# A change to a kernel

A Trainium2 kernel in raw Bass. Each change is traced through the code before it is run; then its result is given, and at the end why.

## The inputs

From the reference program:

~~~python
kernel_name = 'mk_gnn_resnorm_d4_gnn_r16_e4ee1d'
~~~

The reference program's inputs, by name, type and shape:

~~~text
x: float32 [6250, 64]
src: int32 [200000]
dst: int32 [200000]
edge_attr_16: float32 [200000, 16]
edge_attr_8: float32 [200000, 8]
edge_weight: float32 [200000]
L0_gnn_W_rad1: float32 [8, 64]
L0_gnn_b_rad1: float32 [64]
L0_gnn_W_rad2: float32 [64, 64]
L0_gnn_b_rad2: float32 [64]
L0_gnn_W_sph1: float32 [16, 64]
L0_gnn_b_sph1: float32 [64]
L0_gnn_W_sph2: float32 [64, 64]
L0_gnn_b_sph2: float32 [64]
L0_gnn_Wq: float32 [64, 64]
L0_gnn_Wk: float32 [64, 64]
L0_gnn_Wv: float32 [64, 64]
L2_gnn_W1: float32 [32, 68]
L2_gnn_b1: float32 [32]
L2_gnn_W2: float32 [6, 32]
L2_gnn_b2: float32 [6]
L3_gnn_W1: float32 [64, 64]
L3_gnn_b1: float32 [64]
L3_gnn_W2: float32 [64, 64]
L3_gnn_b2: float32 [64]
~~~

## The kernel

This version passes the check below. Parts that the changes do not touch are left out, as marked.

~~~python
import concourse.bass as bass
from concourse import mybir
from contextlib import ExitStack, nullcontext
import numpy as np
F32, BF16, I32, I16, U8 = mybir.dt.float32, mybir.dt.bfloat16, mybir.dt.int32, mybir.dt.int16, mybir.dt.uint8
ALU, ACT, AX = mybir.AluOpType, mybir.ActivationFunctionType, mybir.AxisListType
N_NODES, D = 6250, 64
N_EDGES = 200000
# ... lines 9 to 22 stand in the diff
    made = {}
    def __init__(self, nc):
# ... lines 25 to 41 left out
def by_rows(eng, to, of, landed):
    for rows in (slice(0, MOST), slice(MOST, NL)):
        eng.dma_start(to[rows], of[rows]).then_inc(landed, 16)
ZERO_DMAS = 2 * NB
ZERO_EARLY = 72
ZERO_BY_ACT = 86
def fill_zeros(eng, sorted_rows, zeros, zeroed, begin, end):
# ... lines 49 to 70 stand in the diff
        ps_o = [pb(f"ps_o{u}", [128, 512]) for u in two]
        cols_in, rows_in, tables_in, step = sem("cols_in"), sem("rows_in"), sem("tables_in"), sem("step")
        cols_read, rows_ready, rows_out = sem("cols_read"), sem("rows_ready"), sem("rows_out")
# ... lines 74 to 76 left out
        with nc.Block() as blk:
            @blk.gpsimd
            def _(pool):
                pool.memset(zeros[:], 0.0).then_inc(zeros_made, 1)
            @blk.scalar
            def _(act):
                act.wait_ge(zeros_made, 1)
# ... lines 84 to 106 stand in the diff
                    b, e = groups[i]
                    pe.wait_ge(turned_sb, i + 1)
# ... lines 109 to 128 left out
            def _(dve):
                n = [0]
                def link(ins):
                    n[0] += 1
                    ins.then_inc(step, 1)
                    dve.wait_ge(step, n[0])
# ... lines 135 to 155 left out
                def parts(to, whole):
                    left = rest.rearrange("p (b d) -> p b d", d=whole.shape[2])
                    link(dve.tensor_copy(to[:, :, 0, :], whole))
# ... lines 159 to 165 stand in the diff
                places(1, block_s, True)
                link(dve.tensor_scalar(tbl[:, :, 1], lane, 1.0, None, ALU.add))
                link(dve.tensor_copy(tbl[:, :, 5], node))
                link(dve.tensor_copy(tbl[:, :, 2], weight))
# ... lines 170 to 181 stand in the diff
                dve.scalar_tensor_tensor(key16, block_d, float(NB), block_s, ALU.mult, ALU.add).then_inc(rows_ready, 1)
                dve.wait_ge(rows_ready, 1)
                dve.wait_ge(kept, NB // 2)
                half = NB // 2
# ... lines 186 to 192 stand in the diff
        sb = lambda name, shape, dt: ctx.enter_context(nc.sbuf_tensor(f"sort_{name}", shape, dt))
# ... lines 194 to 234 stand in the diff
        ps_m = [pb(f"ps_m{u}", [128, 512]) for u in two]
        ps_f = pb("ps_f", [128, 512])
        const_in, made = sem("const_in"), sem("made")
        loaded = [sem(f"loaded{u}") for u in two]
# ... lines 239 to 242 left out
        padded, taken = sem.of_pool_dma("padded"), sem("taken")
        H = G // 2
        N_CONST = 16 * 12
# ... lines 246 to 271 stand in the diff
                        sp.wait_ge(rows_read, 2 * it + (u + 1))
# ... lines 273 to 279 stand in the diff
                for u in two:
                    pool.memset(rows[u][:], 0.0)
                pool.memset(one_cols[:], 1.0)
                pool.memset(so_far[:], 0.0)
                pool.memset(count[0][:], 0.0)
                pool.memset(ones[:], 1.0).then_inc(made, 1)
                pool.wait_ge(zeroed, 16 * ZERO_DMAS)
                with pool.Fori(0, NG // 2) as it:
                    for u in two:
                        pool.wait_ge(rows_ready, 2 * it + (u + 1))
                        pool.sem_inc(taken, 1)
                        for j in range(G):
                            pool.indirect_dma_start(
                                out=sorted_rows, out_offset=bass.IndirectOffsetOnAxis(row_at[u][:, j:j + 1], 0),
                                in_=rows[u][:, j, :], in_offset=None,
                                bounds_check=N_SLOTS + SPILL_ROWS - 1, oob_is_err=False).then_inc(stored[u], 16)
                pool.wait_ge(rows_ready, NG + 1)
# ... lines 297 to 303 stand in the diff
                pool.wait_ge(padded, 32)
            @blk.scalar
            def _(act):
                fill_zeros(act, sorted_rows, zeros, zeroed, ZERO_EARLY, ZERO_BY_ACT)
                act.wait_ge(const_in, N_CONST)
                def group(n, first):
                    u = 1 if first == 1 else n[1]
                    n = n[0]
                    for j in range(G):
                        if j in (1, 3):
                            h = j // 2
# ... lines 315 to 321 stand in the diff
                group((0, 0), 0)
                group((1, 1), 1)
# ... lines 324 to 327 left out
            def _(pe):
# ... lines 329 to 332 left out
                def group(n, it, u, first):
                    pe.wait_ge(loaded[u], 64 * it + 64)
# ... lines 335 to 348 stand in the diff
                        nc.tensor.matmul(ps_c[0:NB, 0:NB], hot_d[u][:, j, :], hot_s[u][:, j, :], start=False,
                                         stop=True, skip_group_check=True).then_inc(counted, 1)
# ... lines 351 to 353 left out
                            prefixes(n)
                        if j == H:
# ... lines 356 to 370 stand in the diff
                with pe.Fori(1, NG // 2) as it:
                    for u in two:
# ... lines 373 to 375 left out
            def _(dve):
# ... lines 377 to 380 left out
                def group_hots(g, it, u, first):
                    g_is_0 = isinstance(g, int) and g == 0
                    dve.wait_ge(loaded[u], 64 * it + 64)
                    if not first:
                        dve.wait_ge(mixed, g - 1)
                    dve.tensor_copy(grp[u][:, :, 0:8], tbl[:, bass.ds(g * G, G), :]).then_inc(step, 1)
                    dve.wait_ge(step, 1 if g_is_0 else STEPS * g - (STEPS - 2))
                    dve.scalar_tensor_tensor(grp[u][:, :, 8], grp[u][:, :, 6], float(NB), grp[u][:, :, 7],
# ... lines 389 to 397 stand in the diff
                    ins.then_inc(step, 1)
                    dve.wait_ge(step, value)
                STEPS = 12
                def places(g, it, u, done):
                    at = STEPS * g + 2 if done else STEPS * g + 1
                    k = [0]
                    def nxt(ins):
# ... lines 405 to 417 stand in the diff
                    dve.tensor_scalar(spills[:], rank[:], float(CAP), None, ALU.is_ge).then_inc(flagged, 1)
# ... lines 419 to 430 stand in the diff
                    nxt(dve.tensor_tensor(spill_row[:], spill_ps[:, 0, :], spill_ps[:, 1, :], ALU.subtract))
                    nxt(dve.tensor_tensor(spill_row[:], spill_row[:], upto[:], ALU.add))
                    nxt(dve.scalar_tensor_tensor(spill_row[:], spill_row[:], float(N_SLOTS), slot_row[:],
                                                 ALU.add, ALU.subtract))
                    nxt(dve.tensor_tensor(spill_row[:], spill_row[:], spills[:], ALU.mult))
                    dve.tensor_tensor(row_at[u][:], spill_row[:], slot_row[:], ALU.add).then_inc(rows_ready, 1)
# ... lines 437 to 444 left out
                    places(2 * it, it, 0, 1)
# ... lines 446 to 452 stand in the diff
                dve.tensor_scalar(pad_f[:, 0:1], so_far[:], 1.0 / TE, -0.496, ALU.mult, ALU.add)
# ... lines 454 to 461 stand in the diff
        pb = lambda name, shape: ctx.enter_context(nc.psum_tensor(f"{tag}_{name}", shape, F32))
        sem = ctx.enter_context(Semaphores(nc))
        two = range(2)
# ... lines 465 to 470 left out
        with nc.Block() as blk:
# ... lines 472 to 485 left out
            def _(pe):
                pe.sem_inc(kept, 2)
                with pe.Fori(0, NB // 2) as it:
                    for u in two:
                        pe.wait_ge(staged, 2 * it + (u + 1))
                        pe.sem_inc(taken, 1)
                        nc.tensor.transpose(ps_t[u][0:D, 0:NL], block[u][:], ident[0:NL, 0:NL]).then_inc(turned, 1)
# ... lines 493 to 507 left out
S_LOAD = 2 * Q_LOAD
# ... lines 509 to 513 left out
def build_graph(nc, sorted_rows, q_parts, kv_parts, iota1, ident16, node_sums, w_all, hot_rows, src_rows, counts,
# ... lines 515 to 517 left out
    with ExitStack() as ctx:
        sb = lambda name, shape, dt: ctx.enter_context(nc.sbuf_tensor(f"graph_{name}", shape, dt))
        pb = lambda name, shape, dt=F32: ctx.enter_context(nc.psum_tensor(f"graph_{name}", shape, dt))
        sem = ctx.enter_context(Semaphores(nc))
        two = range(2)
        edges = [sb(f"edges{b}", [128, 2, S_LOAD, ROW], F32) for b in two]
        lanes = [sb(f"lanes{b}", [128, 2, 2, S_LOAD], BF16) for b in two]
# ... lines 525 to 539 left out
        loaded = [sem(f"loaded{b}") for b in two]
# ... lines 541 to 553 left out
        class Quad:
# ... lines 555 to 566 left out
            def rows(self):
# ... lines 568 to 572 left out
            def src(self):
                h = self.load % (QUADS // Q_LOAD)
                return slice(h * S_LOAD, (h + 1) * S_LOAD)
        with nc.Block() as blk:
# ... lines 577 to 684 left out
            def _(pe):
# ... lines 686 to 695 left out
                def count(x):
                    for v in two:
                        if x.it is not None or x.g >= 1:
                            pe.wait_ge(counts_sb, 2 * x.n + (v - 1))
                        for t in two:
                            dst, src = (hot[x.b][:, e, t, x.j, :, v] for e in two)
# ... lines 702 to 755 left out
            def _(dve):
# ... lines 757 to 795 left out
                def message(x):
# ... lines 797 to 799 left out
                    dve.tensor_tensor(parts[x.g % RING][:, :, 0:D].rearrange("p b (a c) -> p b a c", c=8),
                                      ps_kv[x.g % 2][:, :, D:2 * D].rearrange("p b (a c) -> p b a c", c=8),
                                      alpha[:].rearrange("p (b a) -> p b a", b=4).unsqueeze(3)
                                      .to_broadcast([128, 4, 8, 8]), ALU.mult).then_inc(msgs, 1)
# ... lines 804 to 809 left out
                dve.tensor_copy(iota2[:], iota1[:].unsqueeze(2).to_broadcast([128, 128, 2])).then_inc(iota_made, 1)
# ... lines 811 to 835 left out
YB = NB + 1
def spill_messages(nc, io, sorted_rows, qkv_rows, y_rows, y_sb, n_spilled, ident):
    YW = D + 2
    with ExitStack() as ctx:
        sb = lambda name, shape, dt: ctx.enter_context(nc.sbuf_tensor(f"spill_{name}", shape, dt))
        pb = lambda name, shape, dt=F32: ctx.enter_context(nc.psum_tensor(f"spill_{name}", shape, dt))
        sem = ctx.enter_context(Semaphores(nc))
        edges = sb("edges", [TE, ROW], F32)
        before = sb("before", [TE, TE], F32)
        lane_col = sb("lane_col", [TE, 1], F32)
        zeros = sb("zeros", [TE, YB * YW], F32)
        dst_at, src_at, to = sb("dst_at", [TE, 1], I32), sb("src_at", [TE, 1], I32), sb("to", [TE, 1], I32)
        of_dst, of_src = sb("of_dst", [TE, 3 * D], F32), sb("of_src", [TE, 3 * D], F32)
        same, earlier = sb("same", [TE, TE], F32), sb("earlier", [TE, TE], F32)
# ... lines 850 to 854 left out
        const, cleared, loaded, ids = (sem(n) for n in ("const", "cleared", "loaded", "ids"))
        row_ids, matched, summed, ready = (sem(n) for n in ("row_ids", "matched", "summed", "ready"))
        rows, added = sem.of_pool_dma("spill_rows"), sem.of_pool_dma("spill_added")
        step, taken, y_in = sem("step"), sem("taken"), sem("y_in")
# ... lines 859 to 865 stand in the diff
                by_rows(sp, y_rows.rearrange("(p b) c -> p (b c)", b=YB), zeros, const)
                with sp.Fori(0, n) as t:
                    sp.wait_ge(added, 16 * t)
                    sp.sem_inc(taken, 1)
                    sp.dma_start(edges[:], sorted_rows[bass.ds(N_SLOTS + t * TE, TE), :]).then_inc(loaded, 16)
                sp.wait_ge(added, 16 * n)
                sp.sem_inc(taken, 1)
                by_rows(sp, y_sb, y_rows[0:N_NODES, :].rearrange("(p b) c -> p (b c)", b=NB), y_in)
# ... lines 874 to 880 stand in the diff
                    pool.wait_ge(ids, t + 1)
                    pool.sem_inc(taken, 1)
                    pool.indirect_dma_start(out=of_dst[:], out_offset=None, in_=qkv_rows,
                                            in_offset=bass.IndirectOffsetOnAxis(dst_at[:, 0:1], 0)).then_inc(rows, 16)
                    pool.indirect_dma_start(out=of_src[:], out_offset=None, in_=qkv_rows,
                                            in_offset=bass.IndirectOffsetOnAxis(src_at[:, 0:1], 0)).then_inc(rows, 16)
                    pool.wait_ge(ready, t + 1)
                    pool.sem_inc(taken, 1)
                    pool.indirect_dma_start(out=y_rows, out_offset=bass.IndirectOffsetOnAxis(to[:, 0:1], 0),
                                            in_=total[:], in_offset=None, compute_op=ALU.add).then_inc(added, 16)
# ... lines 891 to 897 stand in the diff
                                     ident[0:TE, 0:TE], start=True, stop=True).then_inc(row_ids, 1)
                    pe.wait_ge(matched, t + 1)
# ... lines 900 to 906 stand in the diff
                    def link(ins):
                        k[0] += 1
                        ins.then_inc(step, 1)
                        dve.wait_ge(step, t * 9 + k[0])
                    dve.wait_ge(loaded, 16 * t + 16)
# ... lines 912 to 921 left out
                    dve.wait_ge(rows, 32 * t + 32)
# ... lines 923 to 955 left out
def layer_norm(nc, tag, x, add, scale, tmp, out=None, out_rows=None):
    with ExitStack() as ctx:
        sb = lambda name, shape, dt: ctx.enter_context(nc.sbuf_tensor(f"{tag}_{name}", shape, dt))
# ... lines 959 to 967 left out
                def link(ins):
                    n[0] += 1
                    ins.then_inc(step, 1)
                    dve.wait_ge(step, n[0])
# ... lines 972 to 991 left out
class Chain:
    def __init__(self, eng, sem, k, size):
        self.eng, self.sem, self.k, self.size, self.n = eng, sem, k, size, 0
    def __call__(self, ins):
        self.n += 1
        ins.then_inc(self.sem, 1)
        self.eng.wait_ge(self.sem, self.k * self.size + self.n if self.size else self.n)
# ... lines 999 to 1008 left out
LOADS = ((0, 20), (20, 50))
class Spilled:
    ZB = 3
    def __init__(self, nc, ctx, sem, tag, io, sorted_rows, rows, y_rows, n_pairs, ident, gather, scatter, factor,
                 start_rows=None):
        sb = lambda name, shape, dt: ctx.enter_context(nc.sbuf_tensor(f"{tag}_{name}", shape, dt))
        self.nc, self.io, self.sorted_rows, self.rows, self.y_rows, self.ident = nc, io, sorted_rows, rows, y_rows, ident
        self.n_pairs, self.gather, self.scatter, self.factor = n_pairs, gather, scatter, factor
        self.start_rows = start_rows
        self.edges = sb("edges", [TE, 2, ROW], F32)
        self.before, self.lane_col = sb("before", [TE, TE], F32), sb("lane_col", [TE, 1], F32)
        self.zeros = sb("zeros", [TE, YB // self.ZB * D if start_rows is None else D], F32)
        self.from_at, self.to = sb("from_at", [TE, 2], I32), sb("to", [TE, 2], I32)
        self.of_node = sb("of_node", [TE, 2, D], F32)
        self.same, self.earlier = sb("same", [TE, 2, TE], F32), sb("earlier", [TE, 2, TE], F32)
# ... lines 1024 to 1027 left out
            sem(n) for n in ("const", "cleared", "ids", "row_ids", "matched", "summed", "ready", "spill_step", "taken"))
        self.table = sem("table")
# ... lines 1030 to 1036 stand in the diff
    def write_table(self, eng, xs):
        by_rows(eng, self.rows.rearrange("(p b) d -> p (b d)", b=NB), xs[:].rearrange("p b d -> p (b d)"), self.table)
    def clear(self, pool, first):
        if first:
            pool.memset(self.zeros[:], 0.0).then_inc(self.cleared, 1)
            pool.wait_ge(self.cleared, 1)
        pool.dma_start(self.y_rows.rearrange("(p z b) c -> p z (b c)", z=self.ZB, b=YB // self.ZB),
                       self.zeros[:].unsqueeze(1).to_broadcast([TE, self.ZB, YB // self.ZB * D])).then_inc(self.zeroed, 16)
    def begin(self, pool, y_sb, made):
        pool.memset(self.zeros[:], 0.0).then_inc(self.cleared, 1)
        pool.wait_ge(self.cleared, 1)
        pool.dma_start(self.y_rows[N_NODES:N_NODES + TE, :], self.zeros[:]).then_inc(self.zeroed, 16)
        pool.wait_ge(made, 1)
        for to in (self.y_rows[0:N_NODES, :], self.start_rows):
            pool.dma_start(to.rearrange("(p b) c -> p (b c)", b=NB), y_sb[:].rearrange("p b d -> p (b d)"))\
                .then_inc(self.zeroed, 16)
    def begin_again(self, pool):
        pool.dma_start(self.y_rows[0:N_NODES, :].rearrange("(p b) c -> p (b c)", b=NB),
                       self.start_rows.rearrange("(p b) c -> p (b c)", b=NB)).then_inc(self.zeroed, 16)
    def on_pool(self, pool, k, n, y_sb):
        pool.wait_ge(self.table, 32 * k + 32)
        pool.wait_ge(self.zeroed, 16 * k + (16 if self.start_rows is None else 48))
        with pool.Fori(0, n) as t:
# ... lines 1060 to 1067 left out
            for i in range(2):
                pool.indirect_dma_start(out=self.of_node[:, i, :], out_offset=None, in_=self.rows,
                                        in_offset=bass.IndirectOffsetOnAxis(self.from_at[:, i:i + 1], 0))\
# ... lines 1071 to 1101 left out
            def link(ins):
                i[0] += 1
                ins.then_inc(self.step, 1)
                dve.wait_ge(self.step, m * STEPS + i[0])
# ... lines 1106 to 1143 left out
def spread(nc, tag, n_passes, matrix, gather, scatter, io, sorted_rows, rows, y_rows, n_pairs,
# ... lines 1145 to 1151 left out
    with ExitStack() as ctx:
        sb = lambda name, shape, dt: ctx.enter_context(nc.sbuf_tensor(f"{tag}_{name}", shape, dt))
        pb = lambda name, shape, dt=F32: ctx.enter_context(nc.psum_tensor(f"{tag}_{name}", shape, dt))
        sem = ctx.enter_context(Semaphores(nc))
        two = range(2)
# ... lines 1157 to 1160 left out
        loaded = [[sem(f"mat_loaded{u}{h}") for h in two] for u in two]
# ... lines 1162 to 1264 left out
                    def link(ins):
                        i[0] += 1
                        ins.then_inc(step, 1)
                        dve.wait_ge(step, at + i[0])
# ... lines 1269 to 1309 left out
def smooth(nc, io, sorted_rows, rows, y_rows, n_pairs, ident, ident16, x, out, dinv, xs, parts, y_sb, w_all, hot_rows,
# ... lines 1311 to 1320 left out
    with ExitStack() as ctx:
        sb = lambda name, shape, dt: ctx.enter_context(nc.sbuf_tensor(f"smooth_{name}", shape, dt))
        pb = lambda name, shape, dt=F32: ctx.enter_context(nc.psum_tensor(f"smooth_{name}", shape, dt))
        sem = ctx.enter_context(Semaphores(nc))
        two = range(2)
        hot = [[sb(f"hot{u}{i}", [128, (b - a) // 2, 128, 2], BF16) for i, (a, b) in enumerate(LOADS)] for u in two]
        src = [[sb(f"src{u}{i}", [128, b - a, 128], HOT) for i, (a, b) in enumerate(LOADS)] for u in two]
# ... lines 1328 to 1542 left out
                    def link(ins):
                        i[0] += 1
                        ins.then_inc(step, 1)
                        dve.wait_ge(step, at + i[0])
# ... lines 1547 to 1641 left out
def coefficients(nc, io, x, tmp, coeff):
    P, HD2 = 6, 32
    M = N_NODES * D
    with ExitStack() as ctx:
        sb = lambda name, shape, dt=F32: ctx.enter_context(nc.sbuf_tensor(f"coeff_{name}", shape, dt))
        pb = lambda name, shape: ctx.enter_context(nc.psum_tensor(f"coeff_{name}", shape, F32))
        sem = ctx.enter_context(Semaphores(nc))
        w1, w1t, w2t = sb("w1", [HD2, D + 4]), sb("w1t", [D, HD2]), sb("w2t", [HD2, P])
        b1, b2, ones = sb("b1", [HD2, 1]), sb("b2", [NL, P]), sb("ones", [NL, NL])
        by_feature, whole, mean, sq = sb("by_feature", [NL, D]), sb("whole", [NL, 1]), sb("mean", [NL, 1]), sb("sq", [NL, 1])
        feature_mean, stats, prod = sb("feature_mean", [D, 1]), sb("stats", [HD2, 4]), sb("prod", [HD2, 4])
        h, top, e, total = sb("h", [HD2, 1]), sb("top", [NL, 1]), sb("e", [NL, P]), sb("total", [NL, 1])
        ps_f, ps_m, ps_v, ps_h = (pb(n, [128, 512]) for n in ("ps_f", "ps_m", "ps_v", "ps_h"))
        ps_c = pb("ps_c", [128, 512])
        loaded, step, product, acted, cleared = (sem(n) for n in ("loaded", "step", "product", "acted", "cleared"))
# ... lines 1657 to 1721 left out
        sb = lambda name, shape, dt: ctx.enter_context(nc.sbuf_tensor(f"poly_{name}", shape, dt))
# ... lines 1723 to 1777 left out
def load_layer3(nc, io, w, bias):
    with ExitStack() as ctx:
        loaded = ctx.enter_context(Semaphores(nc))("w3_loaded")
        with nc.Block() as blk:
            @blk.sync
            def _(sp):
                for i in range(2):
                    sp.dma_start(w[i][:], io[f"L3_gnn_W{i + 1}"]).then_inc(loaded, 16)
                    sp.dma_start(bias[i][:], io[f"L3_gnn_b{i + 1}"].rearrange("(a n) -> a n", a=1)
                                 .to_broadcast([NL, D])).then_inc(loaded, 16)
# ... lines 1788 to 1795 stand in the diff
    src_rows = dram("src_rows", [NB, 128, NB, 128], HOT)
    counts = dram("counts", [NB, 128, NB, 128], U8)
    counts_t = dram("counts_t", [NB, 128, NB, 128], U8)
    Semaphores.made = {}
    with ExitStack() as ctx:
        sb = lambda name, shape, dt, c=ctx: c.enter_context(nc.sbuf_tensor(name, shape, dt))
        n_spilled = sb("n_spilled", [TE, 1], I32)
        n_pairs = sb("n_pairs", [TE, 1], I32)
        x = sb("x", [NL, NB, D], F32)
        ident = sb("ident", [128, 128], F32)
        ident16 = sb("ident16", [128, 128], BF16)
        iota1 = sb("iota1", [128, 128], BF16)
# ... lines 1808 to 1824 stand in the diff
            y0_rows = dram("y0_rows", [NL * YB, D + 2], F32)
            y0 = sb("y0", [NL, NB * (D + 2)], F32, graph)
            spill_messages(nc, io, sorted_rows, qkv_rows, y0_rows, y0[:], n_spilled, ident)
# ... lines 1828 to 1839 left out
        rows = dram("rows", [N_NODES, D], F32)
# ... lines 1841 to 1860 left out
def kernel(**inputs):
    import numpy as np
# ... lines 1863 to 1869 stand in the diff
    a["L2_gnn_W1_t"], a["L2_gnn_W2_t"] = (np.ascontiguousarray(a[n].T) for n in ("L2_gnn_W1", "L2_gnn_W2"))
    a["iota"] = np.tile(np.arange(128, dtype=np.float32), (128, 1))
    a["lanes"] = np.arange(128, dtype=np.float32).reshape(128, 1)
# ... lines 1873 to 1876 left out
    io = {n: nc.dram_tensor(f"in_{n}", v.shape, mybir.dt.from_np(v.dtype), kind="ExternalInput").ap()
          for n, v in a.items()}
# ... lines 1879 to 1882 left out
~~~

## The check

Each version is built for the chip and then run in the instruction-level simulator with its race detector on. The run must end, and the outputs must be finite and agree with the reference within bounds. A version can fail by a data race, a semaphore race, a deadlock, NaN or inf, wrong values, a read of memory that it has not written, or a refusal by the build. The simulator fills memory that was never written with NaN and refuses most reads of bytes that still belong to an earlier tile.

## Change 1, to the kernel above

~~~diff
--- before.py
+++ after.py
@@ -9,14 +9,16 @@
 NB = 50
 NL = N_NODES // NB
 TE = 125
-NT = N_EDGES // TE
+ST = 128
 G = 8
+NT = -(-N_EDGES // (ST * 2 * G)) * 2 * G
 NG = NT // G
+N_PADDED = NT * ST
 CAP = 128
 ROW = 70
 DST_LANE, SRC_LANE, W, ONE, DST, SRC = 64, 65, 66, 67, 68, 69
 N_SLOTS = NB * CAP * NB
-SPILL_ROWS = N_EDGES + 384
+SPILL_ROWS = N_PADDED + 384
 HID = 64
 HOT = BF16
 class Semaphores:
@@ -49,22 +51,23 @@
     view = sorted_rows[0:N_SLOTS, :].rearrange("(k b) c -> k (b c)", b=NB // 2)
     for b in range(begin, end):
         eng.dma_start(view[b * CAP:(b + 1) * CAP, :], zeros[:]).then_inc(zeroed, 16)
-def front(nc, io, tbl, key_rows, block_rows, sorted_rows, zeros, zeroed, x, ident, ident16, iota1, w_qkv, qkv, q_parts,
-          kv_parts, qkv_rows, node_sums):
+def front(nc, io, tbl, key_rows, block_rows, sorted_rows, zeros, zeroed, x, ident, ident16, iota1, w_qkv, qkv, q_whole,
+          kv_whole, qkv_rows, node_sums):
     QUAD = 4
     with ExitStack() as ctx:
         sb = lambda name, shape, dt: ctx.enter_context(nc.sbuf_tensor(f"front_{name}", shape, dt))
         pb = lambda name, shape: ctx.enter_context(nc.psum_tensor(f"front_{name}", shape, F32))
         sem = ctx.enter_context(Semaphores(nc))
         two = range(2)
-        under_kv = kv_parts[:].rearrange("p b i d -> p (b i d)").bitcast(F32)
-        under_q = q_parts[:].rearrange("p b i d -> p (b i d)").bitcast(F32)
+        under_kv = kv_whole[:].rearrange("p b i d -> p (b i d)").bitcast(F32)
+        under_q = q_whole[:].rearrange("p b i d -> p (b i d)").bitcast(F32)
         ends = under_kv[:, 0:2 * NT].bitcast(I32).rearrange("p (e t) -> p e t", e=2)
         node, lane, block_d, block_s = (under_kv[:, i * NT:(i + 1) * NT] for i in range(2, 6))
         weight = under_q[:, 0:NT]
         key16 = under_q[:, NT:NT + NT // 2].bitcast(I16)
         block16 = under_q[:, 2 * NT:2 * NT + NT // 2].bitcast(BF16)
         rest = node_sums[:].rearrange("p b c -> p (b c)")[:, 0:NB * D]
+        q_parts, kv_parts = q_whole[0:NL], kv_whole[0:NL]
         iota_f = sb("iota_f", [128, 128], F32)
         xt = [sb(f"xt{u}", [D, QUAD * NL], F32) for u in two]
         ps_t = [pb(f"ps_t{u}", [128, 512]) for u in two]
@@ -84,23 +87,23 @@
                 fill_zeros(act, sorted_rows, zeros, zeroed, 0, ZERO_EARLY)
             @blk.sync
             def _(sp):
-                by_rows(sp, ends[:, 0, :], io["dst_cols"], cols_in)
-                by_rows(sp, ends[:, 1, :], io["src_cols"], cols_in)
-                by_rows(sp, weight, io["weight_cols"], cols_in)
+                sp.dma_start(ends[:, 0, :], io["dst_cols"]).then_inc(cols_in, 16)
+                sp.dma_start(ends[:, 1, :], io["src_cols"]).then_inc(cols_in, 16)
+                sp.dma_start(weight, io["weight_cols"]).then_inc(cols_in, 16)
                 by_rows(sp, x[:], io["x"].rearrange("(p b) d -> p b d", b=NB), tables_in)
                 for i, name in enumerate(("Wq", "Wk", "Wv")):
                     sp.dma_start(w_qkv[:, i * D:(i + 1) * D], io[name]).then_inc(tables_in, 16)
                 sp.dma_start(ident[:], io["ident"]).then_inc(tables_in, 16)
                 sp.dma_start(iota_f[:], io["iota"]).then_inc(tables_in, 16)
                 sp.wait_ge(cols_read, 2)
-                by_rows(sp, ends[:, 0, :], io["dst"].rearrange("(q c) -> q c", q=NL), rows_in)
-                by_rows(sp, ends[:, 1, :], io["src"].rearrange("(q c) -> q c", q=NL), rows_in)
+                sp.dma_start(ends[:, 0, :], io["dst"].rearrange("(q c) -> q c", q=ST)).then_inc(rows_in, 16)
+                sp.dma_start(ends[:, 1, :], io["src"].rearrange("(q c) -> q c", q=ST)).then_inc(rows_in, 16)
                 sp.wait_ge(kept, NB // 2)
                 by_rows(sp, qkv_rows.rearrange("(p b) d -> p (b d)", b=NB), qkv[:].rearrange("p b d -> p (b d)"), rows_out)
                 sp.wait_ge(rows_ready, 1)
-                by_rows(sp, key_rows.rearrange("(q c) -> q c", q=NL), key16, rows_out)
-                by_rows(sp, block_rows.rearrange("(q c) -> q c", q=NL), block16, rows_out)
-                sp.wait_ge(rows_out, 96)
+                sp.dma_start(key_rows.rearrange("(q c) -> q c", q=ST), key16).then_inc(rows_out, 16)
+                sp.dma_start(block_rows.rearrange("(q c) -> q c", q=ST), block16).then_inc(rows_out, 16)
+                sp.wait_ge(rows_out, 64)
             @blk.tensor
             def _(pe):
                 def products(i):
@@ -159,7 +162,7 @@
                     link(dve.tensor_tensor(left, whole, to[:, :, 0, :], ALU.subtract))
                     link(dve.tensor_copy(to[:, :, 1, :], left))
                     link(dve.tensor_tensor(to[:, :, 2, :], left, to[:, :, 1, :], ALU.subtract))
-                dve.wait_ge(cols_in, 96)
+                dve.wait_ge(cols_in, 48)
                 places(0, block_d, True)
                 link(dve.tensor_scalar(tbl[:, :, 0], lane, 1.0, None, ALU.add))
                 link(dve.tensor_copy(tbl[:, :, 4], node))
@@ -170,12 +173,16 @@
                 link(dve.tensor_scalar(tbl[:, :, 3], weight, 0.0, 1.0, ALU.mult, ALU.add))
                 link(dve.tensor_copy(tbl[:, :, 6], block_d))
                 link(dve.tensor_copy(tbl[:, :, 7], block_s))
+                full, part = N_EDGES // ST, N_EDGES % ST
+                for columns in (slice(0, 2), slice(3, 4)):
+                    dve.memset(tbl[part:ST, full:full + 1, columns], 0.0)
+                    link(dve.memset(tbl[:, full + 1:NT, columns], 0.0))
                 dve.wait_ge(tables_in, 112)
                 for i in range(len(groups) + 1):
                     keep(i)
                 dve.tensor_scalar(iota1[:], iota_f[:], 1.0, None, ALU.add)
                 dve.tensor_copy(ident16[:], ident[:])
-                dve.wait_ge(rows_in, 64)
+                dve.wait_ge(rows_in, 32)
                 places(0, block_d, False)
                 places(1, block_s, False)
                 link(dve.tensor_copy(block16, block_d))
@@ -186,7 +193,7 @@
                 for h in two:
                     at = slice(h * half, (h + 1) * half)
                     parts(kv_parts[:, at], qkv[:, at, D:3 * D])
-                dve.wait_ge(rows_out, 96)
+                dve.wait_ge(rows_out, 64)
                 parts(q_parts, qkv[:, :, 0:D])
 def sort_edges(nc, io, tbl, key_rows, block_rows, sorted_rows, zeros, zeroed, n_spilled, n_pairs):
     with ExitStack() as ctx:
@@ -194,41 +201,41 @@
         pb = lambda name, shape: ctx.enter_context(nc.psum_tensor(f"sort_{name}", shape, F32))
         sem = ctx.enter_context(Semaphores(nc))
         two = range(2)
-        iota_blocks = sb("iota_blocks", [TE, NB], F32)
-        tri = sb("tri", [TE, 2, TE], F32)
-        before = sb("before", [TE, 2, TE], BF16)
-        ones = sb("ones", [TE, TE], BF16)
+        iota_blocks = sb("iota_blocks", [ST, NB], F32)
+        tri = sb("tri", [ST, 2, ST], F32)
+        before = sb("before", [ST, 2, ST], BF16)
+        ones = sb("ones", [ST, ST], BF16)
         w1 = sb("w1", [24, 128], F32)
         b1 = sb("b1", [128, 1], F32)
         w2 = sb("w2", [128, D], F32)
-        b2 = sb("b2", [TE, 3, D], F32)
-        key_row = [sb(f"key_row{u}", [TE, G * TE], I16) for u in two]
-        block_row = [sb(f"block_row{u}", [NB, G * TE], BF16) for u in two]
-        attrs = [sb(f"attrs{u}", [24, G * TE], F32) for u in two]
-        grp = [sb(f"grp{u}", [TE, G, 10], F32) for u in two]
-        hot_d = [sb(f"hot_d{u}", [TE, G, NB], BF16) for u in two]
-        hot_s = [sb(f"hot_s{u}", [TE, G, NB], BF16) for u in two]
-        hot_dt = [sb(f"hot_dt{u}", [NB, G * TE], BF16) for u in two]
-        hidden = [sb(f"hidden{u}", [128, G * TE], F32) for u in two]
+        b2 = sb("b2", [ST, 3, D], F32)
+        key_row = [sb(f"key_row{u}", [ST, G * ST], I16) for u in two]
+        block_row = [sb(f"block_row{u}", [NB, G * ST], BF16) for u in two]
+        attrs = [sb(f"attrs{u}", [24, G * ST], F32) for u in two]
+        grp = [sb(f"grp{u}", [ST, G, 10], F32) for u in two]
+        hot_d = [sb(f"hot_d{u}", [ST, G, NB], BF16) for u in two]
+        hot_s = [sb(f"hot_s{u}", [ST, G, NB], BF16) for u in two]
+        hot_dt = [sb(f"hot_dt{u}", [NB, G * ST], BF16) for u in two]
+        hidden = [sb(f"hidden{u}", [128, G * ST], F32) for u in two]
         count = [sb(f"count{u}", [NB, NB], BF16) for u in two]
-        same = sb("same", [TE, G, TE], BF16)
-        picked = sb("picked", [TE, G, NB], F32)
-        rank_in = sb("rank_in", [TE, G], F32)
-        base = sb("base", [TE, G], F32)
-        rank = sb("rank", [TE, G], F32)
-        slot_row = sb("slot_row", [TE, G], F32)
-        spills = sb("spills", [TE, G], BF16)
-        spill_ps = sb("spill_ps", [TE, 2, G], F32)
-        one_cols = sb("one_cols", [TE, G], F32)
-        upto = sb("upto", [TE, G], F32)
-        spill_row = sb("spill_row", [TE, G], F32)
-        so_far = sb("so_far", [TE, 1], F32)
-        biased = sb("biased", [TE, G, D], F32)
-        rows = [sb(f"rows{u}", [TE, G, ROW], F32) for u in two]
-        row_at = [sb(f"row_at{u}", [TE, G], I32) for u in two]
-        pad_f = sb("pad_f", [TE, 2], F32)
-        pad_at = sb("pad_at", [TE, 2], I32)
-        lane_col = sb("lane_col", [TE, 1], F32)
+        same = sb("same", [ST, G, ST], BF16)
+        picked = sb("picked", [ST, G, NB], F32)
+        rank_in = sb("rank_in", [ST, G], F32)
+        base = sb("base", [ST, G], F32)
+        rank = sb("rank", [ST, G], F32)
+        slot_row = sb("slot_row", [ST, G], F32)
+        spills = sb("spills", [ST, G], BF16)
+        spill_ps = sb("spill_ps", [ST, 2, G], F32)
+        one_cols = sb("one_cols", [ST, G], F32)
+        upto = sb("upto", [ST, G], F32)
+        spill_row = sb("spill_row", [ST, G], F32)
+        so_far = sb("so_far", [ST, 1], F32)
+        biased = sb("biased", [ST, G, D], F32)
+        rows = [sb(f"rows{u}", [ST, G, ROW], F32) for u in two]
+        row_at = [sb(f"row_at{u}", [ST, G], I32) for u in two]
+        pad_f = sb("pad_f", [ST, 2], F32)
+        pad_at = sb("pad_at", [ST, 2], I32)
+        lane_col = sb("lane_col", [ST, 1], F32)
         ps_h = [pb(f"ps_h{i}", [128, 512]) for i in two]
         ps_c = pb("ps_c", [128, 512])
         ps_r = [pb(f"ps_r{u}", [128, 512]) for u in two]
@@ -246,26 +253,26 @@
         with nc.Block() as blk:
             @blk.sync
             def _(sp):
-                for dst, src in ((iota_blocks[:], io["iota"][0:TE, 0:NB]), (lane_col[:], io["lanes"][0:TE, :]),
-                                 (tri[:, 0, :], io["tri"][0:TE, 0:TE]), (tri[:, 1, :], io["tri_t"][0:TE, 0:TE]),
+                for dst, src in ((iota_blocks[:], io["iota"][0:ST, 0:NB]), (lane_col[:], io["lanes"][0:ST, :]),
+                                 (tri[:, 0, :], io["tri"][0:ST, 0:ST]), (tri[:, 1, :], io["tri_t"][0:ST, 0:ST]),
                                  (b1[0:HID, :], io["b_sph1"].rearrange("(p a) -> p a", a=1)),
                                  (b1[HID:128, :], io["b_rad1"].rearrange("(p a) -> p a", a=1)),
                                  (w2[0:HID, :], io["W_sph2"]), (w2[HID:128, :], io["W_rad2"]),
-                                 (b2[:, 0, :], io["b_sph2"].rearrange("(a n) -> a n", a=1).to_broadcast([TE, D])),
-                                 (b2[:, 1, :], io["b_rad2"].rearrange("(a n) -> a n", a=1).to_broadcast([TE, D]))):
+                                 (b2[:, 0, :], io["b_sph2"].rearrange("(a n) -> a n", a=1).to_broadcast([ST, D])),
+                                 (b2[:, 1, :], io["b_rad2"].rearrange("(a n) -> a n", a=1).to_broadcast([ST, D]))):
                     sp.dma_start(dst, src).then_inc(const_in, 16)
                 sp.wait_ge(made, 1)
                 sp.dma_start(w1[0:16, 0:HID], io["W_sph1"]).then_inc(const_in, 16)
                 sp.dma_start(w1[16:24, HID:128], io["W_rad1"]).then_inc(const_in, 16)
                 def loads(u, edges):
                     sp.dma_start(key_row[u][:], key_rows[edges].rearrange("(a n) -> a n", a=1)
-                                 .to_broadcast([TE, G * TE])).then_inc(loaded[u], 16)
+                                 .to_broadcast([ST, G * ST])).then_inc(loaded[u], 16)
                     sp.dma_start(block_row[u][:], block_rows[edges].rearrange("(a n) -> a n", a=1)
-                                 .to_broadcast([NB, G * TE])).then_inc(loaded[u], 16)
+                                 .to_broadcast([NB, G * ST])).then_inc(loaded[u], 16)
                     sp.dma_start(attrs[u][0:16, :], io["attr16_t"][:, edges]).then_inc(loaded[u], 16)
                     sp.dma_start(attrs[u][16:24, :], io["attr8_t"][:, edges]).then_inc(loaded[u], 16)
                 for u in two:
-                    loads(u, slice(u * G * TE, (u + 1) * G * TE))
+                    loads(u, slice(u * G * ST, (u + 1) * G * ST))
                 fill_zeros(sp, sorted_rows, zeros, zeroed, ZERO_BY_ACT, ZERO_DMAS)
                 with sp.Fori(0, NG // 2 - 1) as it:
                     for u in two:
@@ -273,7 +280,7 @@
                         sp.sem_inc(taken, 1)
                         sp.wait_ge(hidden_ps, 4 * it + (2 * u + 2))
                         sp.sem_inc(taken, 1)
-                        loads(u, bass.ds((2 * it + (2 + u)) * (G * TE), G * TE))
+                        loads(u, bass.ds((2 * it + (2 + u)) * (G * ST), G * ST))
             @blk.gpsimd
             def _(pool):
                 pool.memset(w1[:], 0.0).then_inc(made, 1)
@@ -297,7 +304,7 @@
                 for i in two:
                     pool.indirect_dma_start(
                         out=sorted_rows, out_offset=bass.IndirectOffsetOnAxis(pad_at[:, i:i + 1], 0),
-                        in_=zeros[0:TE, 0:ROW], in_offset=None,
+                        in_=zeros[0:ST, 0:ROW], in_offset=None,
                         bounds_check=N_SLOTS + SPILL_ROWS - 1, oob_is_err=False).then_inc(padded, 16)
                 for u in two:
                     pool.wait_ge(stored[u], 16 * G * (NG // 2))
@@ -315,7 +322,7 @@
                             act.wait_ge(hidden_ps, 2 * n + (h + 1))
                             if h == 0 and first is None:
                                 act.wait_ge(mixed, n - 1)
-                            act.activation(hidden[u][:, h * H * TE:(h + 1) * H * TE], ps_h[h][:, 0:H * TE],
+                            act.activation(hidden[u][:, h * H * ST:(h + 1) * H * ST], ps_h[h][:, 0:H * ST],
                                            ACT.Silu, bias=b1[:, 0:1]).then_inc(silu, 1)
                         act.wait_ge(counted, n * G + (j + 1))
                         act.activation(count[(j + 1) % 2][:], ps_c[0:NB, 0:NB], ACT.Copy).then_inc(snapped, 1)
@@ -335,14 +342,14 @@
                     def hidden_layer(h):
                         if first != 0:
                             pe.wait_ge(silu, 2 * n + (h - 1))
-                        nc.tensor.matmul(ps_h[h][:, 0:H * TE], w1[:], attrs[u][:, h * H * TE:(h + 1) * H * TE],
+                        nc.tensor.matmul(ps_h[h][:, 0:H * ST], w1[:], attrs[u][:, h * H * ST:(h + 1) * H * ST],
                                          start=True, stop=True).then_inc(hidden_ps, 1)
                     hidden_layer(0)
                     pe.wait_ge(hots, n + 1)
                     for j in range(G):
                         if not (first == 0 and j == 0):
                             pe.wait_ge(snapped, n * G + j)
-                        last = nc.tensor.matmul(ps_r[u][0:TE, j * NB:(j + 1) * NB], hot_dt[u][:, j * TE:(j + 1) * TE],
+                        last = nc.tensor.matmul(ps_r[u][0:ST, j * NB:(j + 1) * NB], hot_dt[u][:, j * ST:(j + 1) * ST],
                                                 count[j % 2][:], start=True, stop=True, skip_group_check=True)
                         if j == G - 1:
                             last.then_inc(based, 1)
@@ -356,15 +363,15 @@
                             pe.wait_ge(silu, 2 * n + 2)
                         if j >= H:
                             for t in (2 * (j - H), 2 * (j - H) + 1):
-                                last = nc.tensor.matmul(ps_m[u][0:TE, t * D:(t + 1) * D],
-                                                        hidden[u][:, t * TE:(t + 1) * TE], w2[:], start=True,
+                                last = nc.tensor.matmul(ps_m[u][0:ST, t * D:(t + 1) * D],
+                                                        hidden[u][:, t * ST:(t + 1) * ST], w2[:], start=True,
                                                         stop=True, skip_group_check=True)
                     last.then_inc(mixed, 1)
                 def prefixes(n):
                     pe.wait_ge(flagged, n)
-                    nc.tensor.matmul(ps_f[0:TE, 0:G], before[:, 1, :], spills[:], start=True, stop=True,
+                    nc.tensor.matmul(ps_f[0:ST, 0:G], before[:, 1, :], spills[:], start=True, stop=True,
                                      skip_group_check=True)
-                    nc.tensor.matmul(ps_f[0:TE, G:2 * G], ones[:], spills[:], start=True, stop=True,
+                    nc.tensor.matmul(ps_f[0:ST, G:2 * G], ones[:], spills[:], start=True, stop=True,
                                      skip_group_check=True).then_inc(prefixed, 1)
                 group(0, 0, 0, 0)
                 group(1, 0, 1, 1)
@@ -389,9 +396,9 @@
                                              ALU.mult, ALU.add)
                     dve.scalar_tensor_tensor(grp[u][:, :, 9], grp[u][:, :, 6], float(NB * CAP), grp[u][:, :, 7],
                                              ALU.mult, ALU.add)
-                    iota3 = iota_blocks[:].unsqueeze(1).to_broadcast([TE, G, NB])
-                    dve.tensor_tensor(hot_d[u][:], iota3, grp[u][:, :, 6:7].to_broadcast([TE, G, NB]), ALU.is_equal)
-                    dve.tensor_tensor(hot_s[u][:], iota3, grp[u][:, :, 7:8].to_broadcast([TE, G, NB]), ALU.is_equal)
+                    iota3 = iota_blocks[:].unsqueeze(1).to_broadcast([ST, G, NB])
+                    dve.tensor_tensor(hot_d[u][:], iota3, grp[u][:, :, 6:7].to_broadcast([ST, G, NB]), ALU.is_equal)
+                    dve.tensor_tensor(hot_s[u][:], iota3, grp[u][:, :, 7:8].to_broadcast([ST, G, NB]), ALU.is_equal)
                     dve.tensor_scalar(hot_dt[u][:], block_row[u][:], lane_col[0:NB, 0:1], None,
                                       ALU.is_equal).then_inc(hots, 1)
                 def link(ins, value):
@@ -405,13 +412,13 @@
                         k[0] += 1
                         link(ins, at + k[0])
                     for j in range(G):
-                        last = dve.scalar_tensor_tensor(same[:, j, :], key_row[u][:, j * TE:(j + 1) * TE],
+                        last = dve.scalar_tensor_tensor(same[:, j, :], key_row[u][:, j * ST:(j + 1) * ST],
                                                         grp[u][:, j, 8:9], before[:, 0, :], ALU.is_equal, ALU.mult,
                                                         accum_out=rank_in[:, j:j + 1])
                     last.then_inc(rows_read, 1)
                     dve.wait_ge(rows_read, g + 1)
                     dve.wait_ge(based, g + 1)
-                    nxt(dve.tensor_tensor(picked[:], ps_r[u][0:TE, 0:G * NB].rearrange("p (g b) -> p g b", g=G),
+                    nxt(dve.tensor_tensor(picked[:], ps_r[u][0:ST, 0:G * NB].rearrange("p (g b) -> p g b", g=G),
                                           hot_s[u][:], ALU.mult))
                     nxt(dve.tensor_reduce(base[:], picked[:], AX.X, ALU.add))
                     nxt(dve.tensor_tensor(rank[:], rank_in[:], base[:], ALU.add))
@@ -419,12 +426,12 @@
                     nxt(dve.scalar_tensor_tensor(slot_row[:], rank[:], float(NB), grp[u][:, :, 9], ALU.mult, ALU.add))
                     dve.wait_ge(mixed, g + 1)
                     dve.wait_ge(stored[u], 16 * G * it)
-                    nxt(dve.tensor_tensor(biased[:], ps_m[u][0:TE, :].rearrange("p (g d) -> p g d", g=G),
-                                          b2[:, 2:3, :].to_broadcast([TE, G, D]), ALU.add))
-                    dve.tensor_tensor(rows[u][:, :, 0:D], biased[:], grp[u][:, :, 2:3].to_broadcast([TE, G, D]), ALU.mult)
+                    nxt(dve.tensor_tensor(biased[:], ps_m[u][0:ST, :].rearrange("p (g d) -> p g d", g=G),
+                                          b2[:, 2:3, :].to_broadcast([ST, G, D]), ALU.add))
+                    dve.tensor_tensor(rows[u][:, :, 0:D], biased[:], grp[u][:, :, 2:3].to_broadcast([ST, G, D]), ALU.mult)
                     dve.tensor_copy(rows[u][:, :, D:ROW], grp[u][:, :, 0:6])
                     dve.wait_ge(prefixed, g + 1)
-                    nxt(dve.tensor_copy(spill_ps[:], ps_f[0:TE, 0:2 * G].rearrange("p (a g) -> p a g", a=2)))
+                    nxt(dve.tensor_copy(spill_ps[:], ps_f[0:ST, 0:2 * G].rearrange("p (a g) -> p a g", a=2)))
                     nxt(dve.tensor_tensor_scan(upto[:], one_cols[:], spill_ps[:, 1, :], so_far[:, 0:1],
                                                ALU.mult, ALU.add))
                     dve.tensor_copy(so_far[:], upto[:, G - 1:G])
@@ -446,7 +453,7 @@
                 places(NG - 1, NG // 2 - 1, 1, 0)
                 at = STEPS * NG
                 dve.tensor_scalar(pad_f[:, 0:1], lane_col[:], so_far[:, 0:1], float(N_SLOTS), ALU.add, ALU.add)
-                link(dve.tensor_scalar(pad_f[:, 1:2], lane_col[:], so_far[:, 0:1], float(N_SLOTS + TE), ALU.add, ALU.add),
+                link(dve.tensor_scalar(pad_f[:, 1:2], lane_col[:], so_far[:, 0:1], float(N_SLOTS + ST), ALU.add, ALU.add),
                      at + 1)
                 dve.tensor_copy(pad_at[:], pad_f[:]).then_inc(rows_ready, 1)
                 dve.wait_ge(rows_ready, NG + 1)
@@ -454,8 +461,8 @@
                 link(dve.tensor_scalar(pad_f[:, 1:2], so_far[:], 0.5 / TE, -0.498, ALU.mult, ALU.add), at + 2)
                 link(dve.tensor_scalar(pad_f[:], pad_f[:], 12582912.0, None, ALU.add), at + 3)
                 link(dve.tensor_scalar(pad_f[:], pad_f[:], 12582911.0, None, ALU.subtract), at + 4)
-                dve.tensor_copy(n_spilled[:], pad_f[:, 0:1])
-                dve.tensor_copy(n_pairs[:], pad_f[:, 1:2])
+                dve.tensor_copy(n_spilled[:], pad_f[0:TE, 0:1])
+                dve.tensor_copy(n_pairs[:], pad_f[0:TE, 1:2])
 def project(nc, tag, x, weights, out, ident, n_out):
     with ExitStack() as ctx:
         sb = lambda name, shape, dt: ctx.enter_context(nc.sbuf_tensor(f"{tag}_{name}", shape, dt))
@@ -859,7 +866,7 @@
         with nc.Block() as blk:
             @blk.sync
             def _(sp):
-                n = sp.value_load(n_spilled[0:1, 0:1], min_val=1, max_val=NT + 1)
+                n = sp.value_load(n_spilled[0:1, 0:1], min_val=1, max_val=N_PADDED // TE + 1)
                 sp.dma_start(before[:], io["tri"][0:TE, 0:TE]).then_inc(const, 16)
                 sp.dma_start(lane_col[:], io["lanes"][0:TE, :]).then_inc(const, 16)
                 sp.wait_ge(cleared, 1)
@@ -874,7 +881,7 @@
                 sp.wait_ge(y_in, 32)
             @blk.gpsimd
             def _(pool):
-                n = pool.value_load(n_spilled[0:1, 0:1], min_val=1, max_val=NT + 1)
+                n = pool.value_load(n_spilled[0:1, 0:1], min_val=1, max_val=N_PADDED // TE + 1)
                 pool.memset(zeros[:], 0.0).then_inc(cleared, 1)
                 pool.wait_ge(const, 64)
                 with pool.Fori(0, n) as t:
@@ -891,7 +898,7 @@
                     pool.wait_ge(added, 16 * t + 16)
             @blk.tensor
             def _(pe):
-                n = pe.value_load(n_spilled[0:1, 0:1], min_val=1, max_val=NT + 1)
+                n = pe.value_load(n_spilled[0:1, 0:1], min_val=1, max_val=N_PADDED // TE + 1)
                 with pe.Fori(0, n) as t:
                     pe.wait_ge(loaded, 16 * t + 16)
                     nc.tensor.matmul(ps_id[0:TE, 0:TE], edges[:, DST:DST + 1].to_broadcast([TE, TE]),
@@ -900,7 +907,7 @@
                     nc.tensor.matmul(ps_sum[0:TE, 0:YW], same[:], msg[:], start=True, stop=True).then_inc(summed, 1)
             @blk.vector
             def _(dve):
-                n = dve.value_load(n_spilled[0:1, 0:1], min_val=1, max_val=NT + 1)
+                n = dve.value_load(n_spilled[0:1, 0:1], min_val=1, max_val=N_PADDED // TE + 1)
                 dve.wait_ge(const, 64)
                 with dve.Fori(0, n) as t:
                     k = [0]
@@ -1030,7 +1037,7 @@
         self.zeroed, self.got, self.fetched, self.added, self.y_in = (
             sem.of_pool_dma(f"{tag}_{n}") for n in ("zeroed", "got", "fetched", "added", "y_in"))
     def count(self, eng):
-        return eng.value_load(self.n_pairs[0:1, 0:1], min_val=1, max_val=N_EDGES // (2 * TE) + 1)
+        return eng.value_load(self.n_pairs[0:1, 0:1], min_val=1, max_val=N_PADDED // (2 * TE) + 1)
     def load_consts(self, sp):
         sp.dma_start(self.before[:], self.io["tri"][0:TE, 0:TE]).then_inc(self.const, 16)
         sp.dma_start(self.lane_col[:], self.io["lanes"][0:TE, :]).then_inc(self.const, 16)
@@ -1788,8 +1795,8 @@
                 sp.wait_ge(loaded, 64)
 def build(nc, io, out):
     dram = lambda name, shape, dt: nc.dram_tensor(name, shape, dt, kind="Internal").ap()
-    key_rows = dram("key_rows", [N_EDGES], I16)
-    block_rows = dram("block_rows", [N_EDGES], BF16)
+    key_rows = dram("key_rows", [N_PADDED], I16)
+    block_rows = dram("block_rows", [N_PADDED], BF16)
     sorted_rows = dram("sorted_rows", [N_SLOTS + SPILL_ROWS, ROW], F32)
     qkv_rows = dram("qkv_rows", [N_NODES, 3 * D], F32)
     hot_rows = dram("hot_rows", [NB, 128, NB, 128], BF16)
@@ -1808,17 +1815,18 @@
         node_sums = sb("node_sums", [NL, NB, D + 2], F32)
         w_all = sb("w_all", [128, NB, NB], F32)
         with ExitStack() as graph:
-            q_parts = sb("q_parts", [NL, NB, 3, D], BF16, graph)
-            kv_parts = sb("kv_parts", [NL, NB, 3, 2 * D], BF16, graph)
+            q_whole = sb("q_whole", [128, NB, 3, D], BF16, graph)
+            kv_whole = sb("kv_whole", [128, NB, 3, 2 * D], BF16, graph)
+            q_parts, kv_parts = q_whole[0:NL], kv_whole[0:NL]
             with ExitStack() as sorting:
                 zeroed = sorting.enter_context(Semaphores(nc))("zeroed")
                 zeros = sb("zeros", [128, NB // 2 * ROW], F32, sorting)
-                tbl = sb("tbl", [NL, NT, 8], F32, sorting)
+                tbl = sb("tbl", [ST, NT, 8], F32, sorting)
                 with ExitStack() as projecting:
                     w_qkv = sb("w_qkv", [D, 3 * D], F32, projecting)
                     qkv = sb("qkv", [NL, NB, 3 * D], F32, projecting)
                     front(nc, io, tbl, key_rows, block_rows, sorted_rows, zeros, zeroed, x, ident, ident16, iota1, w_qkv,
-                          qkv, q_parts, kv_parts, qkv_rows, node_sums)
+                          qkv, q_whole, kv_whole, qkv_rows, node_sums)
                 sort_edges(nc, io, tbl, key_rows, block_rows, sorted_rows, zeros, zeroed, n_spilled, n_pairs)
             build_graph(nc, sorted_rows, q_parts, kv_parts, iota1, ident16, node_sums, w_all, hot_rows, src_rows, counts,
                         counts_t)
@@ -1863,7 +1871,12 @@
     import concourse.bacc as bacc
     from concourse.bass_utils import run_bass_kernel_spmd
     a = {k.replace("L0_gnn_", ""): np.ascontiguousarray(v) for k, v in inputs.items()}
-    cols = lambda v: np.ascontiguousarray(v.reshape(NT, TE).T)
+    pad = np.arange(N_PADDED - N_EDGES, dtype=np.int32)
+    a["dst"] = np.concatenate([a["dst"], (pad // NB % NB).astype(a["dst"].dtype)])
+    a["src"] = np.concatenate([a["src"], (pad % NB).astype(a["src"].dtype)])
+    for name in ("edge_weight", "edge_attr_16", "edge_attr_8"):
+        a[name] = np.concatenate([a[name], np.zeros((N_PADDED - N_EDGES,) + a[name].shape[1:], a[name].dtype)])
+    cols = lambda v: np.ascontiguousarray(v.reshape(NT, ST).T)
     a["dst_cols"], a["src_cols"], a["weight_cols"] = cols(a["dst"]), cols(a["src"]), cols(a.pop("edge_weight"))
     a["attr16_t"] = np.ascontiguousarray(a.pop("edge_attr_16").T)
     a["attr8_t"] = np.ascontiguousarray(a.pop("edge_attr_8").T)
~~~

### Trace

1. The diff, hunk by hunk.
 - Constants: `ST = 128`, `NT` rounded to a multiple of 16, `N_PADDED`, `SPILL_ROWS`.
 - `front`: takes `q_whole`/`kv_whole`, overlays 128 partitions on them, and slices `[0:NL]` for the parts.
 - SP in `front`: seven `by_rows` pairs become single DMAs. `cols_in`, `rows_in` and `rows_out` totals change.
 - DVE in `front`: waits 48, 32 and 64, plus new memsets on `tbl`.
 - `sort_edges`: every edge tile goes from `TE` to `ST` in SBUF and in PSUM slices `ps_h`, `ps_r`, `ps_m`, `ps_f`. Loads, pad scatter and final counts follow.
 - Spill code: `max_val` of `value_load`.
 - `build`: DRAM sizes, 128-partition `q_whole`, `kv_whole`, `tbl`.
 - Host: 704 appended edges.

2. Constants. 200000/2048 = 97.66, so `NT` = 98·16 = 1568, `NG` = 196 (even), and `N_PADDED` = 1568·128 = 200704. The padding is 704 edges.

3. Overlays. `kv_whole` has 50·3·128 = 19200 bf16, which is 9600 fp32 words. `under_kv` uses 6·1568 = 9408. `under_q` has 4800 words: `weight` in 0–1568, `key16` in 1568–2352 (1568 int16), `block16` in 3136–3920. All fit without overlapping each other. `ends`, the blocks and `weight` now have 128 partitions, like `tbl`. `rest` still has 125, and the printed user, `parts`, reads `qkv` and the `[0:NL]` slices, also 125. The body of `places` is left out.

4. Semaphores in `front`.
 - `cols_in`: three DMAs of 16 give 48; DVE waits 48.
 - `rows_in`: two give 32; the wait is 32.
 - `rows_out`: `by_rows` of `qkv` still gives 32, and two singles give 32; both SP and DVE wait 64.
 - `tables_in`: 32 + 48 + 32 = 112, unchanged.

 Every wait demands the full total, so partial DMA completions cannot meet it early. The Trainium skill's page on DMA says only the full count shows that the data landed, and these waits ask for exactly that.

5. Could `parts` overwrite the overlay while a DMA still reads it? `key16` is written from `block_d` and `block_s`, and DVE waits `rows_ready` 1 before `kv_parts` is written. The DMAs read `key16` and `block16`, both under `q_whole`, and `parts(q_parts, ...)` follows `dve.wait_ge(rows_out, 64)`. Ordered.

6. New memsets. `full` = 1562, `part` = 64. `cols` places edge t·128+p at `[p, t]`, so padding begins at t=1562, p=64 and fills t=1563..1567. The first memset covers `tbl[64:128, 1562:1563, columns]`, the second `tbl[:, 1563:1568, columns]`. That is 64 + 5·128 = 704 entries, exact. Columns 0, 1 and 3 are the lanes and ONE.
 Were these columns written unordered just before? Each prior writer is inside `link`, which waits `step` to its own count. The first memset of each pair carries no increment, but its bytes are disjoint from the second's, and the table is read only in `sort_edges`. VectorE is a strict FIFO, and the linked memset behind it is waited for. A start at partition 64 with 64 partitions stays within the range. The extra two increments are counted by `n[0]`; no printed wait on this `step` uses a fixed number.

7. Effect of padding edges. Weight 0 zeroes `rows[:, :, 0:D]` and W; lanes are 0 whereas true lanes run from 1 (`lane + 1`); ONE is 0. So a stored pad looks like an empty slot except in DST and SRC. The `(p b)` layout makes the block node mod 50. Pads have destination nodes 0..14 and source nodes 0..49, so the 704 block pairs are distinct and a bucket grows by at most one. They come last in edge order and displace no real edge's rank. A spilled pad has a valid node index and zero W and ONE, like the zero spill rows apart from its target. The message bodies are left out; nothing printed gives it weight.

8. DRAM shapes. `dst` reshaped with q=128 gives c=1568. `key_rows` and `block_rows` are written whole, 200704 elements. First trip of the later loads takes groups 2 and 3; the last (it=96, u=1) takes group 195, ending at 196·1024 = 200704. The attribute arrays are padded to the same width. No read passes the end.

9. PSUM. `ps_h[h][:, 0:H * ST]` is 512 fp32 = 2048 bytes, exactly one bank, which the Trainium skill's PSUM page allows for one matmul. `ps_r` uses 8·50 = 400 columns, `ps_m` 512, `ps_f` 16. Stationary operands have 128 columns at most, and contractions cover 128 partitions on both sides.

10. Group semaphores. `loaded[u]` gets 64 per trip against `64 * it + 64`: 64, then 3200 at it=49, then 6272 at it=97. `stored[u]` ends at 16·8·98 = 12544, the value Pool waits for. `STEPS * NG` and `NG + 1` follow the new `NG`. `const_in` has 10 + 2 DMAs, 192.

11. Constant tables. `iota` and `lanes` are made with 128 rows. `tri` and `tri_t` are created in left-out lines, so their extent is not printed; the old `[0:TE, 0:TE]` slices fit a larger table. This remains unproven either way.

12. Space in sort, per partition. `tbl` shrinks by 32·32 = 1024 bytes. Growth: `key_row` 96, `block_row` 96, `attrs` 192, `hot_dt` 96, `hidden` 192, `same` 48, `tri`+`before`+`ones` 24+12+6. The total is 762, below 1024. `q_whole` and `kv_whole` keep their bytes per partition.

13. Spill tail. Pad rows are scattered at `so_far`+0..127 and +128..255. A pair of spill tiles reads at most 250 rows past the count, so 256 suffice. The bound `N_PADDED + 384` covers it. `so_far` at most 200704 gives `n_spilled` ≤ 1606 and pairs ≤ 803, matching the new maxima. `pad_f[0:TE]` matches the 125-row outputs; `zeros` has 128 rows.

14. Slices as arguments. `q_whole[0:NL]` is an AP and is indexed again in `parts`; `by_rows` also indexes APs with fewer subscripts than dimensions. `build_graph` receives APs instead of handles; its uses are left out, and indexing works on both.

15. Forecast. Counts, ranges, overlays and orders close. The riskiest new access is the pair of memsets on `tbl`, closed by the `link` before and after. The residual doubt is the extent of `tri` and the bodies of `places` and `build_graph`. A pass is expected.

Verdict before the run: it passes the check (chance of passing: 87 in 100).

### Result

The version passed the check. It also gave the right result on a Trainium2 chip.

## Why change 1 passed

A near version failed with a data race:

~~~text
RaceCondition: Single-core race (core 0)
WRITE(sorted_rows) without proper synchronization with prior op WRITE(sorted_rows) that updates padded to 16, but this WRITE only waited on padded >= 0. Both are SDMA packets (numbered per (queue, engine) ring, over the whole run, in the order their producers registered them): prior is packet #1568 on SWDGE queue 0 (qPoolDynamic) engine 15; current is packet #1569 on SWDGE queue 0 (qPoolDynamic) engine 0: different SDMA engines of one queue, and nothing but a waited semaphore orders packets across engines. Remedy: wait the earlier DMA's semaphore before issuing the later one, or keep every pac [cut]
[cut]
~~~

From that version to this one:

~~~diff
--- before.py
+++ after.py
@@ -454,5 +454,5 @@
                 at = STEPS * NG
                 dve.tensor_scalar(pad_f[:, 0:1], lane_col[:], so_far[:, 0:1], float(N_SLOTS), ALU.add, ALU.add)
-                link(dve.tensor_scalar(pad_f[:, 1:2], lane_col[:], so_far[:, 0:1], float(N_SLOTS + TE), ALU.add, ALU.add),
+                link(dve.tensor_scalar(pad_f[:, 1:2], lane_col[:], so_far[:, 0:1], float(N_SLOTS + ST), ALU.add, ALU.add),
                      at + 1)
                 dve.tensor_copy(pad_at[:], pad_f[:]).then_inc(rows_ready, 1)
~~~

The easiest place to break was the pair of scatters that writes zeros behind the spilled rows. The new `in_=zeros[0:ST, 0:ROW]` makes each `indirect_dma_start` write 128 rows. Both add 16 to `padded`, and only `pool.wait_ge(padded, 32)` follows, so no wait stands between them. They are safe only if their rows are disjoint.

With `float(N_SLOTS + ST)`, the offsets from `so_far` are 0..127 and 128..255, with no row shared. With the near version's `float(N_SLOTS + TE)` they are 0..127 and 125..252, so both write offsets 125, 126 and 127. The message fits exactly: a write of `sorted_rows` updates `padded` to 16, and a second write of `sorted_rows` waited only on `padded >= 0`, on another engine of the Pool queue. In the kernel before the change, 125 rows at a step of `TE` were disjoint too.

The deciding rule comes from the message, and the Trainium skill's DMA page agrees: sharing one queue does not order two DMAs across engines; a waited semaphore does. Both scatters write zeros, so the overlap likely leaves right values; the near version was not run on a chip as far as printed.

The trace in hindsight. The forecast was right. Step 13 decided it in part: it gives the ranges "`so_far`+0..127 and +128..255", which are disjoint, but uses them only for coverage. It does not ask whether the two unordered scatters share a row, and the last step calls the memsets on `tbl` riskiest. Step 9 is false in "contractions cover 128 partitions on both sides": `ps_h` contracts over 24 and `ps_r` over 50; of the four tiles that step lists, only `ps_m` and `ps_f` contract over 128. That was harmless. Steps 7, 11 and 14 rested on left-out lines; the pass settles the extent of `tri` and the use of the slices in `build_graph`.

To carry over. When a change widens the rows of several scatters into one DRAM tensor with no wait between them, recompute each row range with the new width and check that the offset step is at least that width.
